# A change to a kernel

A Trainium2 kernel in raw Bass. Each change is traced through the code before it is run; then its result is given, and at the end why.

## The inputs

The reference program's inputs, by name, type and shape:

~~~text
x: float32 [4, 256, 256]
ctx_512: float32 [4, 256, 64]
L0_attn_Wq: float32 [256, 256]
L0_attn_bq: float32 [256]
L0_attn_Wk: float32 [256, 256]
L0_attn_bk: float32 [256]
L0_attn_Wv: float32 [256, 256]
L0_attn_bv: float32 [256]
L0_attn_Wo: float32 [256, 256]
L0_attn_bo: float32 [256]
L0_xattn_Wq: float32 [64, 64]
L0_xattn_Wk: float32 [64, 64]
L0_xattn_gamma_raw: float32 []
L0_ffn_router_w: float32 [8, 256]
L0_ffn_gate_up_proj: float32 [8, 256, 1024]
L0_ffn_down_proj: float32 [8, 512, 256]
L0_ffn_shared_gate_w: float32 [256, 512]
L0_ffn_shared_up_w: float32 [256, 512]
L0_ffn_shared_down_w: float32 [512, 256]
L1_attn_slope_rate: float32 [16, 1, 1]
L1_attn_w_qkv: float32 [6144, 256]
L1_attn_w_gate: float32 [2048, 256]
L1_attn_w_out: float32 [256, 2048]
L1_attn_norm_w: float32 [2048]
L1_xattn_W: float32 [1, 128]
L1_xattn_b: float32 [1]
L1_ffn_Wg: float32 [2, 256]
L1_ffn_W0a: float32 [512, 256]
L1_ffn_b0a: float32 [512]
L1_ffn_W0b: float32 [256, 512]
L1_ffn_b0b: float32 [256]
L1_ffn_W1a: float32 [512, 256]
L1_ffn_b1a: float32 [512]
L1_ffn_W1b: float32 [256, 512]
L1_ffn_b1b: float32 [256]
~~~

## The kernel

This version passes the check below. Parts that the changes do not touch are left out, as marked.

~~~python
from contextlib import ExitStack
import concourse.bass as bass
from concourse import mybir
from concourse.alu_op_type import AluOpType as ALU
ACT = mybir.ActivationFunctionType
F32 = mybir.dt.float32
F32R = mybir.dt.float32r
U32 = mybir.dt.uint32
I32 = mybir.dt.int32
X = mybir.AxisListType.X
P = 128
B, S, E = 4, 256, 256
T = B * S // P
TB = S // P
K = E // P
# ... lines 16 to 19 left out
NEXP, FI = 8, 512
FB = FI // P
NSLOT = T + NEXP - 1
HALF = B * S // 2
H1, D1 = 16, 128
# ... lines 25 to 28 left out
ds = bass.ds
class Chain:
    def __init__(self, eng, sem, base=0):
        self.eng, self.sem, self.base, self.n = eng, sem, base, 0
    def __call__(self, ins):
        ins.then_inc(self.sem, 1)
        self.n += 1
        self.eng.wait_ge(self.sem, self.base + self.n)
# ... lines 37 to 43 stand in the diff
        cursor = [base]
        def sb(name, shape, dt=F32):
            n = 4
            for s in shape[1:]:
                n *= s
# ... lines 49 to 54 left out
        banks = ctx.enter_context(nc.psum_tensor("banks", [P, 8, 512], F32))
# ... lines 56 to 64 left out
        before = sb("before", [P, P])
        ones = sb("ones", [P, P])
# ... lines 67 to 121 left out
        head_raw = sb("head_raw", [P, 2, K, 3 * D1])
        v_raw = sb("v_raw", [P, K, 2 * D1])
        dn = sb("dn", [P, NEXP, FB, E])
        sd = sb("sd", [P, FB, E])
        hT = sb("hT", [P, FB, HALF])
        gate = sb("gate", [P, 2, HALF])
        xg = sb("xg", [P, 3, E])
# ... lines 129 to 131 left out
        rhT = sb("rhT", [P, 2, FB, P])
        yb = sb("yb", [P, 2, E])
        at_yg = cursor[0]
        yg = sb("yg", [P, T, E])
# ... lines 136 to 147 left out
        slot = sb("slot", [P, T], U32)
        cmp = sb("cmp", [P, NEXP, T])
        cmp2 = sb("cmp2", [1, NSLOT + 1, NEXP])
        tilef = sb("tilef", [1, NSLOT + 1])
        tile_expert = sb("tile_expert", [1, NSLOT + 1], I32)
# ... lines 153 to 156 left out
        wh = sb("wh", [P, 2, K, 3 * D1], F32R)
        wl = sb("wl", [P, 2, K, 3 * D1], F32R)
        vh = sb("vh", [P, K, 2 * D1], F32R)
        vl = sb("vl", [P, K, 2 * D1], F32R)
        cursor[0] = at_g
        heads = sb("heads", [P, H1, B * S])
        cursor[0] = at_c + K * 8 * D1 * 4
# ... lines 164 to 168 left out
        vd = sb("vd", [P, T, 2 * D1])
        gd = sb("gd", [P, 2, B * S])
        wo = sb("wo", [P, H1, E])
# ... lines 172 to 183 left out
        facol = sb("facol", [P, 2 * FB])
        assert cursor[0] <= at_q + 8 * B * S * 4
        cursor[0] = at_c + K * 8 * D1 * 4
        fb = sb("fb", [P, 2, FB, E])
# ... lines 188 to 195 left out
        f0 = sb("f0", [P, 2, FB, S])
        f1 = sb("f1", [P, 2, FB, S])
# ... lines 198 to 205 left out
        tile_no = sb("tile_no", [1, NSLOT + 1])
# ... lines 207 to 209 left out
        slopes = sb("slopes", [P, H1])
        nw = sb("nw", [P, H1])
# ... lines 212 to 223 left out
        var_ready, rstd_ready, xn_ready = sem("var_ready"), sem("rstd_ready"), sem("xn_ready")
# ... lines 225 to 238 left out
        sgu_ready, sgate_ready, sh_ready, sdown_ready, sdown_added = (sem(n) for n in ("sgu_ready", "sgate_ready", "sh_ready", "sdown_ready", "sdown_added"))
        scattered = sem("scattered")
        xg_in = [sem(f"xg_in{i}") for i in range(3)]
        y_stored = [sem(f"y_stored{i}") for i in range(2)]
        yg_in = [sem(f"yg_in{b}") for b in range(B)]
        xg_turned, xgT_out, gu_done, rgate_ready, rh_ready, rh_turned, rhT_out, y_ready, y_out = (
            sem(n) for n in ("xg_turned", "xgT_out", "gu_done", "rgate_ready", "rh_ready", "rh_turned", "rhT_out", "y_ready", "y_out"))
        yg_added = sem("yg_added")
        head_in = [sem(f"head_in{i}") for i in range(2)]
        slopes_in, nw_in, wo_in, late_in, fb_in = sem("slopes_in"), sem("nw_in"), sem("wo_in"), sem("late_in"), sem("fb_in")
        whi_ready, vhi_ready, v_split = sem("whi_ready"), sem("vhi_ready"), sem("v_split")
        v_in = sem("v_in")
        w_split, distance_ready, slopes_negated, powers_ready, decay_ready = (
            sem(n) for n in ("w_split", "distance_ready", "slopes_negated", "powers_ready", "decay_ready"))
# ... lines 253 to 256 left out
        wo_scaled, ms_ready, rms_step, rms_ready, y1_ready, y1_added = (
            sem(n) for n in ("wo_scaled", "ms_ready", "rms_step", "rms_ready", "y1_ready", "y1_added"))
# ... lines 259 to 265 left out
        done, out_done = sem("done"), sem("out_done")
# ... lines 267 to 269 left out
        TOPK_DONE = (24, 42, 55, 66, 76)
        STEPS = B * H0
        TAIL = 5
        SCORE_BANKS = (0, 1, 6)
        def norm_bank(n):
# ... lines 275 to 280 stand in the diff
            return b - 1 if rest == 0 and 1 <= b <= B else None
        block = ctx.enter_context(nc.Block())
        def flat(ap):
            return ap.rearrange("p a b -> p (a b)")
        @block.sync
        def _(sp):
# ... lines 287 to 290 left out
                sp.dma_start(x[:, TB * b:TB * b + TB, :], xv[b]).then_inc(x_in[b], 16)
            for w in range(4):
                sp.dma_start(aw[:, w, :, :], a["aw"][w].rearrange("(k p) n -> p k n", p=P)).then_inc(aw_in[w], 16)
            sp.dma_start(bcol[:], a["abcol"]).then_inc(small_in, 16)
# ... lines 295 to 300 stand in the diff
            sp.dma_start(shared_raw[:, 0], a["sg"].rearrange("(k p) n -> p k n", p=P)).then_inc(shared_in, 16)
            sp.dma_start(shared_raw[:, 1], a["su"].rearrange("(k p) n -> p k n", p=P)).then_inc(shared_in, 16)
            sp.wait_ge(consts, 1)
            for j in range(NSLOT):
                sp.dma_start(sorted_in[j * P:(j + 1) * P, :], zero_row[:]).then_inc(zeroed, 16)
            sp.wait_ge(wo_ready, B)
            sp.wait_ge(adj_summed, B)
            for e in range(NEXP - 3, NEXP):
                sp.dma_start(gu[:, e], a["gu"][e].rearrange("(k p) n -> p k n", p=P)).then_inc(gu_in, 16)
# ... lines 310 to 333 stand in the diff
                sp.dma_start(head_raw[:, i], a["heads"][ds(h, 1)].rearrange("o p k n -> p (o k) n")).then_inc(head_in[i], 16)
            def load_v(h):
                if not isinstance(h, int) or h >= 2:
                    sp.wait_ge(v_split, h)
                pair_no = h // 2
                sp.dma_start(v_raw[:], a["vpairs"][ds(pair_no, 1)].rearrange("o p k n -> p (o k) n")).then_inc(v_in, 16)
# ... lines 340 to 345 stand in the diff
            with sp.Fori(2, H1 - 1, 2) as h:
                load_head(h, 0)
                load_v(h)
                load_head(h + 1, 1)
            sp.wait_ge(masked_ready, 2 * H1)
            sp.dma_start(ex[:], a["ex"]).then_inc(late_in, 16)
            sp.dma_start(eb[:], a["eb"].broadcast_to([P, 1])).then_inc(late_in, 16)
# ... lines 353 to 355 left out
            sp.wait_ge(head_ready, 2 * H1)
            sp.wait_ge(head_out, 2 * H1)
            for i in range(2):
                sp.dma_start(fa[:, i], a["fa"][i].rearrange("(k p) n -> p k n", p=P)).then_inc(fa_in[i], 16)
# ... lines 360 to 370 stand in the diff
                sp.dma_start(ov[b], x[:, TB * b:TB * b + TB, :]).then_inc(out_done, 16)
            sp.wait_ge(out_done, 16 * B)
        @block.gpsimd
        def _(pool):
            step = Chain(pool, const_step)
            step(pool.memset(ones[:], 1.0))
            pool.memset(mhalf[:], -0.5)
            pool.memset(zero_row[:], 0.0)
            pool.affine_select(ident[:], ones[:], [[-1, P]], ALU.is_equal, 0.0, base=0, channel_multiplier=1)
            step(pool.memset(headmask[:], -1.0 / D0 ** 0.5))
            step(pool.affine_select(headmask[:], headmask[:], [[-D0, HB]], ALU.is_ge, 0.0, base=0, channel_multiplier=1))
# ... lines 382 to 384 left out
            pool.iota(tile_no[:], [[1, NSLOT + 1]], base=0, channel_multiplier=0, allow_small_or_imprecise_dtypes=True)
            step(pool.memset(notfirst[:], 1.0))
            pool.memset(notfirst[:, :, 0:1], 0.0)
            pool.affine_select(before[:], ones[:], [[1, P]], ALU.is_gt, 0.0, base=0, channel_multiplier=-1)\
                .then_inc(consts, 1)
            step(pool.iota(span[:], [[-1, S]], base=P, channel_multiplier=1, allow_small_or_imprecise_dtypes=True))
            pool.affine_select(span[:], span[:], [[-1, S]], ALU.is_ge, BIG, base=P, channel_multiplier=1)\
                .then_inc(span_ready, 1)
            def root(n, slot):
                pool.wait_ge(var_ready, n + 1)
                pool.tensor_tensor(rstd[:, slot], ve[:, slot], mhalf[:], ALU.pow).then_inc(rstd_ready, 1)
            root(0, 0)
            root(1, 1)
            root(2, 0)
            root(3, 1)
# ... lines 400 to 403 left out
            step(pool.tensor_copy(rwh[:], rw[:]))
            pool.tensor_tensor(rwl[:], rw[:], rwh[:].bitcast(F32), ALU.subtract).then_inc(rw_split, 1)
            def split_shared(i):
                w, part, k = i // (2 * K), i // K % 2, i % K
                hi, lo = ((sgh, sgl), (suh, sul))[w]
                if part == 0:
                    pool.tensor_tensor(hi[:, k], shared_raw[:, w, k], ones[:, 0:1].broadcast_to([P, FI]), ALU.mult)\
# ... lines 411 to 415 left out
            def roots_of(b, n):
                pool.wait_ge(var_ready, b * 2 + B + 1 + n)
                pool.tensor_tensor(rstd[:, 0], ve[:, 0], mhalf[:], ALU.pow).then_inc(rstd_ready, 1)
            for n in range(STEPS + TAIL):
                b, h = divmod(n, H0)
                if n < STEPS:
# ... lines 422 to 424 left out
                    pool.tensor_tensor(qm[:, n % QM, :], qT[:, h // HB, ds(b * S, S)],
                                       headmask[:, h % HB:h % HB + 1].broadcast_to([P, S]), ALU.mult)\
# ... lines 427 to 441 left out
            roots_of(B - 1, 1)
            pool.wait_ge(zeroed, 16 * NSLOT)
            pool.wait_ge(slot_ready, 1)
            for t in range(T):
# ... lines 446 to 465 stand in the diff
                    if h == 0:
                        pool.wait_ge(sdown_ready, B)
# ... lines 468 to 483 stand in the diff
                for half in range(2):
                    pool.wait_ge(squared, 2 * h + half + 1)
                    pool.tensor_tensor(square_sum[:, half], square_sum[:, half], squares[:, half], ALU.add)\
# ... lines 487 to 508 stand in the diff
                add_squares(h)
                split_head(h + 3, 1)
                add_squares(h + 1)
            add_squares(H1 - 2)
            add_squares(H1 - 1)
            pool.wait_ge(rms_step, 1)
            pool.memset(rhalf[:], -0.5).then_inc(rms_step, 1)
            pool.wait_ge(rms_step, 2)
            pool.tensor_tensor(rms[:], ms[:], rhalf[:], ALU.pow).then_inc(rms_ready, 1)
            for i in range(2):
# ... lines 519 to 530 stand in the diff
        @block.vector
        def _(dve):
            ln = Chain(dve, ln_step)
            def norm_stats(link, src, slot, n_sem=var_ready):
                for t in range(TB):
                    last = dve.bn_stats(stats[:, slot, t, :], src[t])
                link(last)
                for t in range(TB):
                    last = dve.bn_aggr(mv[:, slot, t, :], stats[:, slot, t, :])
                link(last)
                dve.tensor_scalar(ve[:, slot, :], mv[:, slot, :, 1], EPS, None, ALU.add).then_inc(var_ready, 1)
            def normalise(dst, src, slot):
                for t in range(TB):
                    last = dve.tensor_scalar(dst[t], src[t], mv[:, slot, t, 0:1], rstd[:, slot, t:t + 1],
                                             ALU.subtract, ALU.mult)
                return last
            def tiles(buf, b):
                return [buf[:, TB * b + t, :] for t in range(TB)]
# ... lines 549 to 564 left out
            def topk_parts(first, last):
                for r in range(first, last):
                    topk_part(*divmod(r, TOPK_PARTS))
            for b in range(B + 1):
                if b < B:
                    dve.wait_ge(x_in[b], 16)
                    norm_stats(ln, tiles(x, b), b % 2)
                if b >= 1:
                    dve.wait_ge(rstd_ready, b)
                    normalise(tiles(xn, b - 1), tiles(x, b - 1), (b - 1) % 2).then_inc(xn_ready, TB)
            dve.wait_ge(small_in, 48)
            low_part(0, 0)
            for b in range(B):
                if b + 1 < B:
                    low_part(b + 1, b + 1)
                topk_parts(TOPK_DONE[0] * b // B, TOPK_DONE[0] * (b + 1) // B)
# ... lines 581 to 586 stand in the diff
            gs(dve.reciprocal(gam[:, 2:3], gam[:, 1:2]))
            dve.tensor_scalar(gam[:, 1:2], gam[:, 2:3], -1.0, 1.0, ALU.mult, ALU.add)
            gs(dve.tensor_scalar(gam[:, 3:4], gam[:, 2:3], 0.25, None, ALU.mult))
            def reached_threshold(b):
                at = (TOPK - 1) % 8
# ... lines 592 to 596 left out
            def sparse_adjacency(b):
                dve.wait_ge(mask_step, b + 1)
                dve.wait_ge(tanh_ready, b + 1)
                dve.scalar_tensor_tensor(flat(adj[:]), flat(tanh_sim[:]), 1.0, flat(mask[:]), ALU.add, ALU.mult)\
                    .then_inc(adj_ready, 1)
            def epilogue(b, part, link):
                xb = x[:, ds(b * TB, TB), :]
                if part == "heads":
# ... lines 605 to 607 left out
                    dve.tensor_tensor(on[:].rearrange("p t (h d) -> p (t h) d", h=H0),
                                      ps[4 + b % 2][:].rearrange("p (a d) -> p a d", d=D0),
                                      flat(prec[:]).unsqueeze(2).broadcast_to([P, TB * H0, D0]),
                                      ALU.mult).then_inc(o_out, 1)
# ... lines 612 to 622 left out
                elif part == "statistics":
                    norm_stats(link, [x[:, ds(b * TB + t, 1), :] for t in range(TB)], 0)
                elif part == "norm":
                    dve.wait_ge(rstd_ready, b * 2 + B + 1)
                    link(normalise([on[:, t, :] for t in range(TB)], [x[:, ds(b * TB + t, 1), :] for t in range(TB)], 0))
                elif part == "add norm":
                    link(dve.scalar_tensor_tensor(xb, on[:], gam[:, 1:2], xb, ALU.mult, ALU.add))
                elif part == "add adjacency":
                    link(dve.scalar_tensor_tensor(xb, adj_sum[:], gam[:, 3:4], xb, ALU.mult, ALU.add))
                else:
                    dve.wait_ge(rstd_ready, b * 2 + B + 2)
                    normalise([xn[:, ds(b * TB + t, 1), :] for t in range(TB)],
                              [x[:, ds(b * TB + t, 1), :] for t in range(TB)], 0).then_inc(xn_ready, TB)
            def shared_hidden(i):
                dve.wait_ge(sgate_ready, i + 1)
                wait_past(dve, sdown_ready, (i // FB) * 2)
                dve.tensor_tensor(hT[:, i % FB, :], ps[2 + 2 * (i % 2)][:], gate[:, i % 2, :], ALU.mult)\
                    .then_inc(sh_ready, 1)
            def shared_added(b):
                dve.wait_ge(sdown_ready, b + 1)
# ... lines 643 to 645 left out
            for n in range(STEPS + TAIL):
# ... lines 647 to 663 left out
                if h < H0 - 2:
                    first, n_rounds = TOPK_DONE[b], TOPK_DONE[b + 1] - TOPK_DONE[b]
                    topk_parts(first + n_rounds * h // (H0 - 2), first + n_rounds * (h + 1) // (H0 - 2))
# ... lines 667 to 673 left out
            shared_hidden(0)
            low_part(2 * B - 2, B - 2)
            epilogue(B - 1, "adjacency", link)
            shared_hidden(1)
            for part in ("residual", "statistics", "norm", "add norm", "add adjacency", "statistics"):
                epilogue(B - 1, part, link)
            shared_hidden(2)
            epilogue(B - 1, "third norm", link)
            shared_hidden(3)
# ... lines 683 to 690 left out
            link(dve.tensor_tensor(hit[:], lg[:], toplg[:].unsqueeze(2).broadcast_to([P, T, NEXP]), ALU.is_equal))
            link(dve.tensor_tensor(hit[:], hit[:], rev[:].unsqueeze(1).broadcast_to([P, T, NEXP]), ALU.mult))
            link(dve.tensor_reduce(which[:], hit[:], X, ALU.max))
            dve.tensor_tensor(onehot[:].rearrange("p e t -> p t e"), rev[:].unsqueeze(1).broadcast_to([P, T, NEXP]),
                              which[:].unsqueeze(2).broadcast_to([P, T, NEXP]), ALU.is_equal).then_inc(onehot_ready, 1)
            dve.wait_ge(counts_ready, 1)
            total = ps[0][:, 128:128 + T * NEXP]
            link(dve.tensor_tensor_scan(flat(upto[:]), flat(notfirst[:]), total, 0.0, ALU.mult, ALU.add))
            link(dve.tensor_tensor(flat(place[:]), flat(upto[:]), total, ALU.subtract))
            link(dve.tensor_tensor(flat(place[:]), ps[0][:, 64:64 + T * NEXP], flat(place[:]), ALU.add))
            link(dve.tensor_tensor(cmp[:], upto[:, :, T - 1:T].broadcast_to([P, NEXP, T]),
                                   steps128[:].unsqueeze(1).broadcast_to([P, NEXP, T]), ALU.is_gt))
            link(dve.tensor_reduce(ntiles[:], cmp[:], X, ALU.add))
            link(dve.tensor_tensor_scan(ends[:], ones[:, 0:NEXP], ntiles[:], 0.0, ALU.mult, ALU.add))
            link(dve.tensor_tensor(starts[:], ends[:], ntiles[:], ALU.subtract))
            link(dve.scalar_tensor_tensor(place[:], starts[:].unsqueeze(2).broadcast_to([P, NEXP, T]), float(P), place[:],
                                          ALU.mult, ALU.add))
            link(dve.tensor_tensor(place[:], place[:], onehot[:], ALU.mult))
            link(dve.tensor_reduce(slotf[:], place[:].rearrange("p e t -> p t e"), X, ALU.add))
            dve.tensor_copy(slot[:], slotf[:]).then_inc(slot_ready, 1)
            link(dve.tensor_tensor(cmp2[:], ends[0:1, :].unsqueeze(1).broadcast_to([1, NSLOT + 1, NEXP]),
                                   tile_no[:].unsqueeze(2).broadcast_to([1, NSLOT + 1, NEXP]), ALU.is_le))
            link(dve.tensor_reduce(tilef[:], cmp2[:], X, ALU.add))
# ... lines 714 to 720 stand in the diff
                wait_past(dve, rh_turned, j - 1)
                dve.tensor_tensor(rh[:, j % 2], ps[2 + 4 * (j % 2)][:], rgate[:, j % 2], ALU.mult).then_inc(rh_ready, 1)
            def routed_out(j):
                dve.wait_ge(y_ready, j + 1)
                wait_past(dve, y_stored[j % 2], 16 * (j // 2))
                dve.tensor_copy(yb[:, j % 2, :], ps[4][:, 0:E]).then_inc(y_out, 1)
            for j in range(NSLOT + 2):
                if j < NSLOT:
# ... lines 729 to 734 stand in the diff
            def late_norm(n, stage, residual):
                for b in range(B + 1):
                    if b < B:
                        residual(b)
                        norm_stats(ln3, tiles(x, b), b % 2)
                    if b >= 1:
                        dve.wait_ge(rstd_ready, n + b)
                        normalise(tiles(xn, b - 1), tiles(x, b - 1), (b - 1) % 2).then_inc(xn_ready, TB)
                    if b >= 2:
                        low_part(stage * B + b - 2, b - 2)
                low_part(stage * B + B - 1, B - 1)
            def add_routed(b):
                dve.wait_ge(yg_in[b], 16 * TB)
                dve.wait_ge(sdown_added, b + 1)
# ... lines 749 to 761 stand in the diff
                    dve.wait_ge(scores_ready, 2 * h + p + 1)
                    wait_past(dve, head_ready, 2 * h + p - 1)
                    dve.tensor_tensor(masked[:, p], banks[:, 4:6, 0:S + P],
                                      decay[:, ds(h, 1), :].broadcast_to([P, TB, S + P]), ALU.mult).then_inc(masked_ready, 1)
            def gate_head(h, i):
                dve.wait_ge(gd_out, h + 1)
                for p in range(2):
                    dve.wait_ge(head_ready, 2 * h + p + 1)
                    dve.scalar_tensor_tensor(heads[:, ds(h, 1), p * HALF:(p + 1) * HALF], gd[:, i, p * HALF:(p + 1) * HALF],
                                             1.0, ps[6 + p][:], ALU.add, ALU.mult).then_inc(head_out, 1)
# ... lines 772 to 783 left out
            dve.tensor_scalar(ms[:], ps[2][:, 0:T], 1.0 / (H1 * D1), 1e-6, ALU.mult, ALU.add).then_inc(rms_step, 1)
            dve.wait_ge(late_in, 48)
            dve.tensor_scalar(wj[:], ones[0:C, :], ex[:, 1:2], None, ALU.mult).then_inc(ex_ready, 1)
# ... lines 787 to 789 left out
            l45 = Chain(dve, ln45_step)
            def add_linear(b):
                dve.wait_ge(y1_ready, b + 1)
                for t in range(TB):
                    last = dve.scalar_tensor_tensor(x[:, TB * b + t, :], ps[b % 2][:, t * E:(t + 1) * E],
# ... lines 795 to 805 stand in the diff
                xb = x[:, TB * b:TB * b + TB, :]
# ... lines 807 to 821 stand in the diff
                for m in range(FB):
                    last = dve.tensor_scalar(f1[:, b % 2, m, :], ps[4 + m // 2][:, (m % 2) * S:(m % 2 + 1) * S],
                                             facol[:, FB + m:FB + m + 1], 0.0, ALU.add, ALU.max)
                last.then_inc(f1_out, 1)
            def combine(b):
                link = Chain(dve, f_step, 3 * b)
                dve.wait_ge(f_ready, 2 * b + 2)
                brow2 = fbrow[:, 0:1, :].broadcast_to([P, TB, E]), fbrow[:, 1:2, :].broadcast_to([P, TB, E])
                link(dve.tensor_tensor(y0[:], ps[2][:].rearrange("p (t e) -> p t e", t=TB), brow2[0], ALU.add))
                link(dve.tensor_tensor(y1[:], ps[3][:].rearrange("p (t e) -> p t e", t=TB), brow2[1], ALU.add))
                for t in range(TB):
                    last = dve.scalar_tensor_tensor(x[:, TB * b + t, :], y0[:, t, :], choice[:, t, 0:1],
                                                    x[:, TB * b + t, :], ALU.mult, ALU.add)
                link(last)
                for t in range(TB):
                    last = dve.scalar_tensor_tensor(x[:, TB * b + t, :], y1[:, t, :], choice[:, t, 1:2],
                                                    x[:, TB * b + t, :], ALU.mult, ALU.add)
                last.then_inc(x_final, 1)
            def choose(b):
# ... lines 841 to 845 left out
                ch(dve.tensor_scalar(choice[:, :, 1:2], choice[:, :, 0:1], -1.0, 1.0, ALU.mult, ALU.add))
            for b in range(B):
                add_linear(b)
                norm_stats(l45, tiles(x, b), b % 2)
                add_pair(b)
                norm_stats(l45, tiles(x, b), b % 2)
                dve.wait_ge(rstd_ready, 4 * B + 2 * b + 2)
                normalise(tiles(xn, b), tiles(x, b), b % 2).then_inc(xn_ready, TB)
# ... lines 854 to 864 left out
        def _(act):
            def high_part(n, b):
                act.wait_ge(xT_ready, n + 1)
                act.activation(xh[:, :, b * S:(b + 1) * S], ps[norm_bank(n)][:].rearrange("p (k s) -> p k s", k=K), ACT.Copy)\
                    .then_inc(xh_ready, 1)
            def distances(first, last):
                for h in range(first, last):
                    act.activation(alibi[:, h, :], span[:], ACT.Copy, scale=SLOPES[h]).then_inc(alibi_ready, 1)
            act.wait_ge(span_ready, 1)
            distances(0, 8)
            for i, dst in enumerate((cQ, cQ, cK, cK)):
                act.wait_ge(ctx_qk, i + 1)
                act.activation(dst[:, (i % 2) * 512:(i % 2) * 512 + 512], ps[3 + i][0:C, :], ACT.Copy)\
                    .then_inc(ctx_qk_out, 1)
            def weight_high(w):
                act.wait_ge(aw_in[w], 16)
                act.activation(awh[:, w], aw[:, w], ACT.Copy).then_inc(awh_ready, 1)
# ... lines 882 to 893 left out
            for i in range(B):
                act.wait_ge(sim_ready, i + 1)
                act.activation(sim[:, TB * i:TB * i + TB, :], ps[3 + i][:].rearrange("p (t s) -> p t s", t=TB), ACT.Copy,
# ... lines 897 to 903 left out
            def oT_high(b):
                act.wait_ge(oT_ready, b + 1)
                act.activation(flat(oh[:]), ps[7][:], ACT.Copy).then_inc(oh_ready, 1)
            def shared_gate(i):
                act.wait_ge(sgu_ready, i + 1)
                wait_past(act, sh_ready, i - 1)
                act.activation(gate[:, i % 2, :], ps[1 + 2 * (i % 2)][:], ACT.Silu).then_inc(sgate_ready, 1)
            for n in range(STEPS + TAIL):
# ... lines 912 to 925 left out
                if 3 <= n < STEPS + 3:
                    act.wait_ge(pT_ready, n - 2)
                    wait_past(act, pv_ready, n - 4)
                    act.activation(prT[:, (n - 3) % 2, :], ps[2 + (n - 3) % 2][:, 0:3 * P], ACT.Copy).then_inc(pT_out, 1)
# ... lines 930 to 932 left out
            shared_gate(0)
            oT_high(B - 1)
            high_part(2 * B - 2, B - 2)
            for i in range(1, FB):
                shared_gate(i)
            act.wait_ge(logits_ready, 1)
            act.activation(lgT[:, 0:HALF], ps[0][0:NEXP, :], ACT.Copy).then_inc(lgT_out, 1)
            high_part(2 * B - 1, B - 1)
            act.wait_ge(top_ready, 1)
            act.activation(score[:], toplg[:], ACT.Sigmoid).then_inc(score_ready, 1)
# ... lines 943 to 949 stand in the diff
                wait_past(act, gu_done, j - 1)
                act.activation(xgT[:, j % 2].rearrange("p k r -> p (k r)"), ps[0][:, 0:E], ACT.Copy).then_inc(xgT_out, 1)
            def routed_gate(j):
                act.wait_ge(gu_done, j + 1)
                wait_past(act, rh_ready, j - 1)
                act.activation(rgate[:, j % 2], ps[1 + 4 * (j % 2)][:], ACT.Silu).then_inc(rgate_ready, 1)
            def turned_hidden(j):
                act.wait_ge(rh_turned, j + 1)
                wait_past(act, y_ready, j - 1)
                act.activation(flat(rhT[:, j % 2]), ps[3 + 4 * (j % 2)][:], ACT.Copy).then_inc(rhT_out, 1)
            turned_rows(0)
            for j in range(NSLOT + 1):
                if j < NSLOT:
                    routed_gate(j)
                if j + 1 < NSLOT:
# ... lines 965 to 976 stand in the diff
                pair_a, pair_b = banks[:, 0:2, :], banks[:, 2:4, :]
                if what == "q":
                    act.wait_ge(qd_ready, h + 1)
                    wait_past(act, scores_ready, 2 * h - 2)
# ... lines 981 to 1020 left out
            unit(H1 - 2, 0)
            square(H1 - 1, 0)
            square(H1 - 1, 1)
            act.wait_ge(si_out, 1)
            for t in range(T):
# ... lines 1026 to 1033 stand in the diff
            for b in range(B):
                act.wait_ge(up_ready, 2 * b + 1)
                wait_past(act, f_ready, 2 * b - 3)
                for m in range(FB):
# ... lines 1038 to 1041 left out
        def _(pe):
            def product3(dst, lh, ll, rh, rl, first, last):
                pe.matmul(dst, lh, rh, start=first, stop=False)
# ... lines 1045 to 1144 left out
            def shared_up(i):
                half, m = divmod(i, FB)
                cols, mc = slice(half * HALF, (half + 1) * HALF), slice(m * P, (m + 1) * P)
                wait_past(pe, sh_ready, i - 1)
                for bank, hi, lo in ((1, sgh, sgl), (2, suh, sul)):
                    for k in range(K):
                        last = product3(ps[bank + 2 * (i % 2)][:], hi[:, k, mc], lo[:, k, mc], xh[:, k, cols], xl[:, k, cols],
                                        k == 0, k == K - 1)
                last.then_inc(sgu_ready, 1)
            def shared_down(half):
                pe.wait_ge(sd_in, 16)
                pe.wait_ge(sh_ready, FB * (half + 1))
                for b in range(2):
                    wait_past(pe, sdown_added, 2 * half)
                    for t in range(TB):
                        tc = slice((b * TB + t) * P, (b * TB + t + 1) * P)
                        for m in range(FB):
                            last = pe.matmul(ps[5 + b][:, t * E:(t + 1) * E], hT[:, m, tc], sd[:, m, :],
                                             start=(m == 0), stop=(m == FB - 1))
                    last.then_inc(sdown_ready, 1)
# ... lines 1165 to 1179 left out
            shared_up(0)
# ... lines 1181 to 1183 left out
            shared_up(1)
            heads_out(B - 1)
            shared_up(2)
            shared_up(3)
# ... lines 1188 to 1200 left out
            for t in range(T):
                last = pe.transpose(ps[0][:, t * NEXP:(t + 1) * NEXP], lgT[:, t * P:(t + 1) * P], ident[0:NEXP, 0:NEXP])
            last.then_inc(logits_ready, 1)
            pe.wait_ge(onehot_ready, 1)
# ... lines 1205 to 1211 stand in the diff
                if j == 0:
                    pe.wait_ge(slot_ready, 1)
                wait_past(pe, xgT_out, j)
                for k in range(K):
                    last = pe.transpose(ps[0][:, k * P:(k + 1) * P], xg[:, j % 3, k * P:(k + 1) * P], ident[:])
                last.then_inc(xg_turned, 1)
# ... lines 1218 to 1229 left out
            def turn_hidden(j):
                pe.wait_ge(rh_ready, j + 1)
                wait_past(pe, rhT_out, j - 1)
                for m in range(FB):
                    last = pe.transpose(ps[3 + 4 * (j % 2)][:, m * P:(m + 1) * P], rh[:, j % 2, m * P:(m + 1) * P], ident[:])
                last.then_inc(rh_turned, 1)
            def down(j, e):
                pe.wait_ge(rhT_out, j + 1)
                wait_past(pe, y_out, j)
# ... lines 1239 to 1245 stand in the diff
            turn_rows(0)
            experts = {}
            for j in range(NSLOT + 2):
                if j < NSLOT:
                    experts[j] = gate_up(j)
                if j + 1 < NSLOT:
                    turn_rows(j + 1)
                if 1 <= j <= NSLOT:
# ... lines 1254 to 1262 stand in the diff
            def project_head(h, i, what):
                c = "qkg".index(what) * D1
                if what == "q":
                    pe.wait_ge(w_split, h + 1)
# ... lines 1267 to 1277 left out
                for half in range(2):
                    hc = slice(half * HALF, (half + 1) * HALF)
                    for k in range(K):
                        last = product3(ps[dst + half][:], wh[:, i, k, c:c + D1], wl[:, i, k, c:c + D1],
                                        xh[:, k, hc], xl[:, k, hc], k == 0, k == K - 1)
                last.then_inc(s_, 1)
            def project_v(h, u):
# ... lines 1285 to 1289 left out
                for t in range(4):
                    tc = slice((4 * u + t) * P, (4 * u + t + 1) * P)
                    for k in range(K):
                        last = product3(ps[t // 2][:, (t % 2) * 2 * D1:(t % 2 + 1) * 2 * D1], xh[:, k, tc], xl[:, k, tc],
                                        vh[:, k, :], vl[:, k, :], k == 0, k == K - 1)
# ... lines 1295 to 1305 left out
            def head_pair(h, i, p):
# ... lines 1307 to 1309 left out
                for j in range(2):
                    t = (2 * p + j) * TB
                    pe.matmul(ps[6 + p][:, j * S:(j + 1) * S], vd[:, t, i * D1:(i + 1) * D1], masked[:, p, j, 0:S], start=True, stop=False)
                    last = pe.matmul(ps[6 + p][:, j * S + P:(j + 1) * S], vd[:, t + 1, i * D1:(i + 1) * D1], masked[:, p, j, S:S + P],
# ... lines 1314 to 1344 left out
            pe.wait_ge(wo_scaled, 1)
            pe.wait_ge(head_out, 2 * H1)
            pe.wait_ge(gd_out, H1)
            def project_heads(b):
                wait_past(pe, y1_added, b - 1)
                for t in range(TB):
                    tc = slice((TB * b + t) * P, (TB * b + t + 1) * P)
                    for h in range(H1):
                        last = pe.matmul(ps[b % 2][:, t * E:(t + 1) * E], heads[:, h, tc], wo[:, h, :],
# ... lines 1354 to 1357 left out
            for t in range(T):
                last = pe.matmul(ps[2][:, t:t + 1], flat(square_sum[:])[:, t * P:(t + 1) * P], ones[:, 0:1], start=True, stop=True)
# ... lines 1360 to 1362 left out
                last = pe.matmul(ps[3][:, t:t + 1], ctx2[:, t * P:(t + 1) * P], ex[:, 0:1], start=True, stop=True)
            last.then_inc(pair_ready, 1)
            for b in range(B):
                pe.matmul(ps[4 + b // 2][:, (b % 2) * S:(b % 2 + 1) * S], wj[:], ctx2[:, b * S:(b + 1) * S],
# ... lines 1367 to 1376 stand in the diff
            pe.wait_ge(pair_out, T)
            pe.wait_ge(fa_split, 2)
            pe.wait_ge(fg_split, 1)
            pe.wait_ge(fb_in, 32)
# ... lines 1381 to 1387 left out
            def up(b):
                cols = slice(b * S, (b + 1) * S)
                for i, s_free in enumerate((f0_out, f1_out)):
                    wait_past(pe, s_free, b)
                    for m in range(FB):
# ... lines 1393 to 1397 left out
            def down_experts(b):
                for i, (f, s_out) in enumerate(((f0, f0_out), (f1, f1_out))):
                    pe.wait_ge(s_out, b + 1)
                    wait_past(pe, x_final, b)
                    for t in range(TB):
                        tc = slice(t * P, (t + 1) * P)
                        for m in range(FB):
                            last = pe.matmul(ps[2 + i][:, t * E:(t + 1) * E], f[:, b % 2, m, tc], fb[:, i, m, :],
                                             start=(m == 0), stop=(m == FB - 1))
# ... lines 1407 to 1413 left out
def kernel(**inputs):
# ... lines 1415 to 1421 left out
    w = g["L1_attn_w_qkv"].reshape(H1, 3, D1, E)
    wg = g["L1_attn_w_gate"].reshape(H1, 1, D1, E)
    heads = np.concatenate([w[:, :2], wg], axis=1)
    arrays = {
# ... lines 1426 to 1428 left out
        "abcol": np.concatenate([cols(g["L0_attn_bq"]), cols(g["L0_attn_bk"])], axis=1),
        "abrow": np.stack([g["L0_attn_bv"], g["L0_attn_bo"]]),
        "xw": np.stack([g["L0_xattn_Wq"].T, g["L0_xattn_Wk"].T], axis=1),
# ... lines 1432 to 1438 left out
        "slopes": g["L1_attn_slope_rate"].reshape(1, H1),
        "heads": heads.reshape(H1, 3 * D1, K, P).transpose(0, 3, 2, 1),
        "vpairs": w[:, 2].reshape(H1 // 2, 2 * D1, K, P).transpose(0, 3, 2, 1),
        "nw": cols(g["L1_attn_norm_w"]),
        "wo": g["L1_attn_w_out"].T.reshape(H1, D1, E).transpose(1, 0, 2),
# ... lines 1444 to 1448 left out
        "facol": np.concatenate([cols(g["L1_ffn_b0a"]), cols(g["L1_ffn_b1a"])], axis=1),
# ... lines 1450 to 1456 left out
    sorted_in = nc.dram_tensor("sorted_in", (NSLOT * P, E), F32).ap()
    sorted_out = nc.dram_tensor("sorted_out", (NSLOT * P, E), F32).ap()
    decoder(nc, aps, sorted_in, sorted_out, out)
    return run_bass_kernel_spmd(nc, [arrays], core_ids=[0]).results[0]["out"]
~~~

## The check

Each version is built for the chip and then run in the instruction-level simulator with its race detector on. The run must end, and the outputs must be finite and agree with the reference within bounds. A version can fail by a data race, a semaphore race, a deadlock, NaN or inf, wrong values, a read of memory that it has not written, or a refusal by the build. The simulator fills memory that was never written with NaN and refuses most reads of bytes that still belong to an earlier tile. The race detector takes semaphore waits and drains, with what follows from them, as order. Queue order serves between TensorE's matmuls and transposes, except in the row-tile case below; on another engine it does not order a compute instruction's write after an earlier compute instruction's read, whatever the distance. It also counts as data races, when nothing orders them, two engines on one PSUM bank and 32-partition quadrant, reads included; two matmuls from different row tiles of one tiling mode into one bank and quadrant; and two Pool instructions in which different Q7 cores both read or both write the same 16 partitions, the cores being counted from each operand's start partition. A wait on an engine's compute instruction covers its earlier compute instructions. Most reads of SBUF or PSUM bytes last written under another tensor's name are refused, padding included.

## Change 1, to the kernel above

~~~diff
--- before.py
+++ after.py
@@ -37,7 +37,7 @@
 def wait_past(eng, sem, value):
     if not isinstance(value, int) or value > 0:
         eng.wait_ge(sem, value)
-def decoder(nc, a, sorted_in, sorted_out, out, STOP=9):
+def decoder(nc, a, sorted_in, sorted_out, out):
     ctx = ExitStack()
     with ctx:
         base = -(-nc.sbuf_base // 64) * 64
@@ -275,6 +275,7 @@
             return 6 if n == 2 * B - 2 else 7
         EPILOGUE = ((7, "heads"), (9, "low"), (11, "adjacency"), (13, "residual"), (14, "statistics"), (16, "norm"),
                     (17, "add norm"), (18, "add adjacency"), (19, "statistics"), (22, "third norm"))
+        BEFORE = 2
         SLOPES = [2.0 ** (-0.5 * (i + 1)) for i in range(H0)]
         def batch_at(n, offset):
             b, rest = divmod(n - offset, H0)
@@ -295,6 +296,8 @@
             sp.dma_start(brow[:], a["abrow"].rearrange("(o r) n -> o r n", o=1).broadcast_to([P, 2, E])).then_inc(small_in, 16)
             sp.dma_start(gam[:, 0:1], a["gamma"].broadcast_to([P, 1])).then_inc(small_in, 16)
             sp.dma_start(rw[:], a["rw"]).then_inc(rw_in, 16)
+            sp.dma_start(slopes[:], a["slopes"].broadcast_to([P, H1])).then_inc(slopes_in, 16)
+            sp.dma_start(nw[:], a["nw"]).then_inc(nw_in, 16)
             for e in range(NEXP - 3):
                 sp.dma_start(gu[:, e], a["gu"][e].rearrange("(k p) n -> p k n", p=P)).then_inc(gu_in, 16)
             sp.wait_ge(v_ready, B)
@@ -310,24 +313,6 @@
             sp.dma_start(sd[:], a["sd"].rearrange("(f p) n -> p f n", p=P)).then_inc(sd_in, 16)
             for e in range(NEXP):
                 sp.dma_start(dn[:, e], a["dn"][e].rearrange("(f p) n -> p f n", p=P)).then_inc(dn_in, 16)
-            def load_tile(j):
-                wait_past(sp, xg_turned, j - 2)
-                sp.dma_start(xg[:, j % 3, :], sorted_in[j * P:(j + 1) * P, :]).then_inc(xg_in[j % 3], 16)
-            sp.wait_ge(scattered, 16 * T)
-            for j in range(3):
-                load_tile(j)
-            for j in range(NSLOT):
-                if j + 3 < NSLOT:
-                    load_tile(j + 3)
-                sp.wait_ge(y_out, j + 1)
-                sp.dma_start(sorted_out[j * P:(j + 1) * P, :], yb[:, j % 2, :]).then_inc(y_stored[j % 2], 16)
-            if STOP <= 3:
-                sp.wait_ge(done, 1)
-                sp.dma_start(out.rearrange("b (t p) e -> p (b t) e", p=P), x[:]).then_inc(out_done, 16)
-                sp.wait_ge(out_done, 16)
-                return
-            sp.dma_start(slopes[:], a["slopes"].broadcast_to([P, H1])).then_inc(slopes_in, 16)
-            sp.dma_start(nw[:], a["nw"]).then_inc(nw_in, 16)
             def load_head(h, i):
                 if not isinstance(h, int) or h >= 2:
                     sp.wait_ge(w_split, h - 1)
@@ -340,6 +325,17 @@
             load_head(0, 0)
             load_v(0)
             load_head(1, 1)
+            def load_tile(j):
+                wait_past(sp, xg_turned, j - 2)
+                sp.dma_start(xg[:, j % 3, :], sorted_in[j * P:(j + 1) * P, :]).then_inc(xg_in[j % 3], 16)
+            sp.wait_ge(scattered, 16 * T)
+            for j in range(3):
+                load_tile(j)
+            for j in range(NSLOT):
+                if j + 3 < NSLOT:
+                    load_tile(j + 3)
+                sp.wait_ge(y_out, j + 1)
+                sp.dma_start(sorted_out[j * P:(j + 1) * P, :], yb[:, j % 2, :]).then_inc(y_stored[j % 2], 16)
             sp.wait_ge(yg_added, B)
             sp.wait_ge(xl_ready, 3 * B)
             sp.dma_start(wo[:], a["wo"]).then_inc(wo_in, 16)
@@ -360,11 +356,6 @@
             sp.dma_start(fg[:], a["fg"]).then_inc(fg_in, 16)
             sp.dma_start(facol[:], a["facol"]).then_inc(facol_in, 16)
             sp.dma_start(fbrow[:], a["fbrow"].rearrange("(o r) n -> o r n", o=1).broadcast_to([P, 2, E])).then_inc(facol_in, 16)
-            if STOP < 6:
-                sp.wait_ge(done, 1)
-                sp.dma_start(out.rearrange("b (t p) e -> p (b t) e", p=P), x[:]).then_inc(out_done, 16)
-                sp.wait_ge(out_done, 16)
-                return
             ov = out.rearrange("b (t p) e -> b p t e", p=P)
             for b in range(B):
                 sp.wait_ge(x_final, b + 1)
@@ -446,20 +437,22 @@
                 pool.wait_ge(xs_ready, t + 1)
                 pool.indirect_dma_start(out=sorted_in, out_offset=bass.IndirectOffsetOnAxis(ap=slot[:, t:t + 1], axis=0),
                                         in_=xn[:, t, :], in_offset=None).then_inc(scattered, 16)
-            for i in range(2):
-                pool.wait_ge(y_stored[i], 16 * ((NSLOT + 1 - i) // 2))
-            for t in range(T):
-                pool.indirect_dma_start(out=yg[:, t, :], out_offset=None, in_=sorted_out,
-                                        in_offset=bass.IndirectOffsetOnAxis(ap=slot[:, t:t + 1], axis=0))\
-                    .then_inc(yg_in[t // TB], 16)
-            if STOP <= 3:
-                return
             pool.wait_ge(y_ready, NSLOT)
             pool.iota(distance[:, 0:S], [[1, S]], base=0, channel_multiplier=-1, allow_small_or_imprecise_dtypes=True)
             step(pool.iota(distance[:, S:S + P], [[1, P]], base=0, channel_multiplier=-1, allow_small_or_imprecise_dtypes=True))
             pool.tensor_scalar(distance[:], distance[:], 0.0, None, ALU.max).then_inc(distance_ready, 1)
-            for b in range(B):
-                root(3 * B + b, b % 2)
+            for i in range(2):
+                pool.wait_ge(y_stored[i], 16 * ((NSLOT + 1 - i) // 2))
+            def gather(first, last):
+                for t in range(first, last):
+                    pool.indirect_dma_start(out=yg[:, t, :], out_offset=None, in_=sorted_out,
+                                            in_offset=bass.IndirectOffsetOnAxis(ap=slot[:, t:t + 1], axis=0))\
+                        .then_inc(yg_in[t // TB], 16)
+            gather(0, 4)
+            root(3 * B, 0)
+            gather(4, 6)
+            root(3 * B + 1, 1)
+            gather(6, T)
             def split_head(h, i):
                 if isinstance(h, int) and h < 2:
                     pool.wait_ge(head_in[i], 16)
@@ -468,16 +461,18 @@
                 else:
                     pool.wait_ge(head_in[i], 8 * (h - i) + 16)
                     pool.wait_ge(gd_ready, h - 1)
-                pool.tensor_tensor(wh[:, i].rearrange("p k n -> p (k n)"), head_raw[:, i].rearrange("p k n -> p (k n)"),
-                                   ones[:, 0:1].broadcast_to([P, K * 3 * D1]), ALU.mult).then_inc(whi_ready, 1)
+                if not isinstance(h, int) or h > 0:
+                    pool.tensor_tensor(wh[:, i].rearrange("p k n -> p (k n)"), head_raw[:, i].rearrange("p k n -> p (k n)"),
+                                       ones[:, 0:1].broadcast_to([P, K * 3 * D1]), ALU.mult).then_inc(whi_ready, 1)
                 pool.wait_ge(whi_ready, h + 1)
                 pool.tensor_tensor(wl[:, i], head_raw[:, i], wh[:, i].bitcast(F32), ALU.subtract).then_inc(w_split, 1)
             def split_v(h):
                 pool.wait_ge(v_in, 8 * h + 16)
                 if not isinstance(h, int) or h >= 2:
                     pool.wait_ge(vd_ready, h)
-                pool.tensor_tensor(vh[:].rearrange("p k n -> p (k n)"), v_raw[:].rearrange("p k n -> p (k n)"),
-                                   ones[:, 0:1].broadcast_to([P, K * 2 * D1]), ALU.mult).then_inc(vhi_ready, 2)
+                if not isinstance(h, int) or h > 0:
+                    pool.tensor_tensor(vh[:].rearrange("p k n -> p (k n)"), v_raw[:].rearrange("p k n -> p (k n)"),
+                                       ones[:, 0:1].broadcast_to([P, K * 2 * D1]), ALU.mult).then_inc(vhi_ready, 2)
                 pool.wait_ge(vhi_ready, h + 2)
                 pool.tensor_tensor(vl[:], v_raw[:], vh[:].bitcast(F32), ALU.subtract).then_inc(v_split, 2)
             def add_squares(h):
@@ -487,22 +482,24 @@
                         .then_inc(square_added, 1)
             split_head(0, 0)
             split_v(0)
-            split_head(1, 1)
+            root(3 * B + 2, 0)
+            root(3 * B + 3, 1)
             pool.wait_ge(powers_ready, H1)
             pool.affine_select(decay[:, :, 0:S], decay[:, :, 0:S], [[0, H1], [1, S]], ALU.is_ge, 0.0, base=0, channel_multiplier=-1)
             pool.affine_select(decay[:, :, S:S + P], decay[:, :, S:S + P], [[0, H1], [1, P]], ALU.is_ge, 0.0, base=0,
                                channel_multiplier=-1).then_inc(decay_ready, 1)
+            split_head(1, 1)
             pool.wait_ge(xl_ready, 3 * B)
             step(pool.memset(square_sum[:], 0.0))
-            pool.wait_ge(wo_in, 16)
-            pool.wait_ge(nw_in, 16)
-            step(pool.tensor_scalar(nw[:], nw[:], 0.5, None, ALU.mult))
-            pool.tensor_tensor(wo[:], wo[:], nw[:].unsqueeze(2).broadcast_to([P, H1, E]), ALU.mult).then_inc(wo_scaled, 1)
             split_head(2, 0)
             split_v(2)
             add_squares(0)
             split_head(3, 1)
             add_squares(1)
+            pool.wait_ge(wo_in, 16)
+            pool.wait_ge(nw_in, 16)
+            step(pool.tensor_scalar(nw[:], nw[:], 0.5, None, ALU.mult))
+            pool.tensor_tensor(wo[:], wo[:], nw[:].unsqueeze(2).broadcast_to([P, H1, E]), ALU.mult).then_inc(wo_scaled, 1)
             with pool.Fori(2, H1 - 2, 2) as h:
                 split_head(h + 2, 0)
                 split_v(h + 2)
@@ -519,12 +516,10 @@
                 pool.wait_ge(fa_in[i], 16)
                 step(pool.tensor_copy(fah[:, i], fa[:, i]))
                 pool.tensor_tensor(fal[:, i], fa[:, i], fah[:, i].bitcast(F32), ALU.subtract).then_inc(fa_split, 1)
-            if STOP == 4:
-                return
             for b in range(B):
                 root(4 * B + 2 * b, b % 2)
                 root(4 * B + 2 * b + 1, b % 2)
-                if b == 0 and STOP > 5:
+                if b == 0:
                     pool.wait_ge(fg_in, 16)
                     step(pool.tensor_copy(fgh[:], fg[:]))
                     pool.tensor_tensor(fgl[:], fg[:], fgh[:].bitcast(F32), ALU.subtract).then_inc(fg_split, 1)
@@ -581,6 +576,8 @@
                 dve.wait_ge(v_ready, b + 1)
                 dve.tensor_tensor(v[:, TB * b:TB * b + TB, :], ps[2][:].rearrange("p (t e) -> p t e", t=TB),
                                   brow[:, 0:1, :].broadcast_to([P, TB, E]), ALU.add).then_inc(v_out, 1)
+            dve.wait_ge(slopes_in, 16)
+            dve.tensor_scalar(slopes[:], slopes[:], -1.0, None, ALU.mult).then_inc(slopes_negated, 1)
             gs = Chain(dve, gam_step, 1)
             dve.wait_ge(gam_step, 1)
             gs(dve.tensor_scalar(gam[:, 1:2], gam[:, 1:2], 1.0, None, ALU.add))
@@ -714,7 +711,7 @@
             dve.tensor_scalar(tile_expert[:], tilef[:], float(NEXP - 1), None, ALU.min).then_inc(tile_ready, 1)
             shared_added(0)
             shared_added(1)
-            for i in range(FB, 2 * FB):
+            for i in range(FB, FB + BEFORE):
                 shared_hidden(i)
             def routed_hidden(j):
                 dve.wait_ge(rgate_ready, j + 1)
@@ -729,6 +726,8 @@
                     routed_hidden(j)
                 if j >= 2:
                     routed_out(j - 2)
+            for i in range(FB + BEFORE, 2 * FB):
+                shared_hidden(i)
             shared_added(2)
             shared_added(3)
             ln3 = Chain(dve, ln3_step)
@@ -749,13 +748,6 @@
                 dve.tensor_tensor(x[:, TB * b:TB * b + TB, :], x[:, TB * b:TB * b + TB, :],
                                   yg[:, TB * b:TB * b + TB, :], ALU.add).then_inc(yg_added, 1)
                 dve.wait_ge(yg_added, b + 1)
-            if STOP == 3:
-                for b in range(B):
-                    add_routed(b)
-                dve.drain().then_inc(done, 1)
-                return
-            dve.wait_ge(slopes_in, 16)
-            dve.tensor_scalar(slopes[:], slopes[:], -1.0, None, ALU.mult).then_inc(slopes_negated, 1)
             late_norm(3 * B, 2, add_routed)
             def mask_scores(h, i):
                 for p in range(2):
@@ -795,11 +787,6 @@
                                                     rms[:, TB * b + t:TB * b + t + 1], x[:, TB * b + t, :], ALU.mult, ALU.add)
                 last.then_inc(y1_added, 1)
                 dve.wait_ge(y1_added, b + 1)
-            if STOP == 4:
-                for b in range(B):
-                    add_linear(b)
-                dve.drain().then_inc(done, 1)
-                return
             def add_pair(b):
                 dve.wait_ge(rstd_ready, 4 * B + 2 * b + 1)
                 l45(normalise(tiles(xn, b), tiles(x, b), b % 2))
@@ -807,15 +794,6 @@
                 l45(dve.scalar_tensor_tensor(xb, xn[:, TB * b:TB * b + TB, :], 1.0 - 0.6, xb, ALU.mult, ALU.add))
                 dve.wait_ge(pair_out, TB * b + TB)
                 l45(dve.scalar_tensor_tensor(xb, pair[:, TB * b:TB * b + TB, :], 0.6, xb, ALU.mult, ALU.add))
-            if STOP == 5:
-                for b in range(B):
-                    add_linear(b)
-                    norm_stats(l45, tiles(x, b), b % 2)
-                    add_pair(b)
-                    norm_stats(l45, tiles(x, b), b % 2)
-                    dve.wait_ge(rstd_ready, 4 * B + 2 * b + 2)
-                dve.drain().then_inc(done, 1)
-                return
             def relu_hidden(b):
                 dve.wait_ge(up_ready, 2 * b + 2)
                 wait_past(dve, f_ready, 2 * b - 2)
@@ -943,7 +921,7 @@
             act.wait_ge(score_ready, 1)
             for t in range(T):
                 act.activation(xn[:, t, :], xn[:, t, :], ACT.Copy, scale=score[:, t:t + 1]).then_inc(xs_ready, 1)
-            for i in range(FB, 2 * FB):
+            for i in range(FB, FB + BEFORE):
                 shared_gate(i)
             def turned_rows(j):
                 act.wait_ge(xg_turned, j + 1)
@@ -965,12 +943,17 @@
                     turned_rows(j + 1)
                 if j >= 1:
                     turned_hidden(j - 1)
-            if STOP == 3:
-                return
+            for i in range(FB + BEFORE, 2 * FB):
+                shared_gate(i)
             act.wait_ge(slopes_negated, 1)
             act.wait_ge(distance_ready, 1)
             for h in range(H1):
                 act.activation(decay[:, h, :], distance[:], ACT.Exp, scale=slopes[:, h:h + 1]).then_inc(powers_ready, 1)
+            act.wait_ge(sdown_ready, B)
+            act.wait_ge(head_in[0], 16)
+            act.activation(wh[:, 0], head_raw[:, 0], ACT.Copy).then_inc(whi_ready, 1)
+            act.wait_ge(v_in, 16)
+            act.activation(vh[:], v_raw[:], ACT.Copy).then_inc(vhi_ready, 2)
             for b in range(B):
                 high_part(2 * B + b, b)
             def evacuate(h, i, what):
@@ -1026,8 +1009,6 @@
                 act.wait_ge(pair_ready, 3 + 2 * (t // (2 * TB)))
                 act.activation(pair[:, t, :], ps[4 + t // (2 * TB)][:, (t // TB % 2) * S:(t // TB % 2 + 1) * S], ACT.Sigmoid,
                                bias=si[:, t:t + 1]).then_inc(pair_out, 1)
-            if STOP < 6:
-                return
             for b in range(B):
                 high_part(3 * B + b, b)
             act.wait_ge(facol_in, 32)
@@ -1205,7 +1186,7 @@
             pe.matmul(ps[0][:, 64:64 + T * NEXP], before[:], flat(onehot[:]), start=True, stop=True)
             pe.matmul(ps[0][:, 128:128 + T * NEXP], ones[:], flat(onehot[:]), start=True, stop=True).then_inc(counts_ready, 1)
             shared_down(0)
-            for i in range(FB, 2 * FB):
+            for i in range(FB, FB + BEFORE):
                 shared_up(i)
             def turn_rows(j):
                 pe.wait_ge(xg_in[j % 3], 16 * (j // 3 + 1))
@@ -1239,7 +1220,7 @@
                 for m in range(FB):
                     last = pe.matmul(ps[4][:, 0:E], rhT[:, j % 2, m, :], dn[:, ds(e, 1), m, :], start=(m == 0), stop=(m == FB - 1))
                 last.then_inc(y_ready, 1)
-            pe.wait_ge(sh_ready, 2 * FB)
+            pe.wait_ge(sh_ready, FB + BEFORE)
             pe.wait_ge(tile_ready, 1)
             pe.wait_ge(gu_in, 16 * NEXP)
             pe.wait_ge(dn_in, 16 * NEXP)
@@ -1254,9 +1235,11 @@
                     turn_hidden(j - 1)
                 if j >= 2:
                     down(j - 2, experts.pop(j - 2))
+            for i in range(FB + BEFORE, 2 * FB):
+                if i % 2:
+                    pe.wait_ge(y_out, NSLOT)
+                shared_up(i)
             shared_down(1)
-            if STOP == 3:
-                return
             for b in range(B):
                 transpose_norm(2 * B + b, b)
             pe.wait_ge(xl_ready, 3 * B)
@@ -1367,10 +1350,8 @@
                           start=True, stop=True).then_inc(pair_ready, 1)
             for b in range(1, B):
                 project_heads(b)
-                if b >= 1 and STOP >= 6:
+                if b >= 1:
                     transpose_norm(3 * B + b - 1, b - 1)
-            if STOP < 6:
-                return
             transpose_norm(4 * B - 1, B - 1)
             pe.wait_ge(xl_ready, 4 * B)
             pe.wait_ge(y1_added, B)
~~~

### Trace

1. The hunks in order.
 - `STOP` goes from the signature and `BEFORE = 2` appears.
 - SP: `slopes` and `nw` load early; the first `load_head`/`load_v` calls (`head_raw`, `v_raw`) move ahead of the `xg` loads; STOP exits go.
 - Pool: `distance` moves before the `y_stored` waits; the gathers are split 4/2/2 around `root(12)` and `root(13)`; `wh` for h=0 and `vh` for pair 0 are no longer written by Pool; `root(14)` and `root(15)` follow `split_v(0)`; `split_head(1, 1)` moves behind `decay_ready`; scaling of `wo` moves after `add_squares(1)`.
 - DVE: `slopes` is negated early; shared units 6, 7 come after the routed loop.
 - ACT: the same two gates move; ACT writes `wh[:, 0]` and `vh`.
 - PE: `shared_up(6)`, `shared_up(7)` move after the routed loop, and the wait becomes `sh_ready >= FB + BEFORE`.

2. Constants: T=8, TB=2, FB=4, NSLOT=15, B=4. Units 4 and 5 run before routing on all three engines, so `sh_ready` reaches 6. The PE wait `pe.wait_ge(sh_ready, FB + BEFORE)` is 6 and is met.

3. Do shared units 6 and 7 collide with routed banks? Unit i uses banks 1, 2 when even and 3, 4 when odd. Routed readers use banks 1, 2 for even j and 5, 6 for odd j, 3 or 7 for turned hidden, 4 for y, 0 for turned rows. The last routed user of banks 1, 2 is j=14. `turn_hidden(14)` on PE waits `rh_ready >= 15`; DVE read `ps[2]` there, after `rgate_ready` 15, which covers ACT's read of `ps[1]`. So `shared_up(6)`, later on PE, finds both free. For unit 7, bank 3 was last read by `turned_hidden(14)`; `down(14)` waits `rhT_out >= 15`. Bank 4 was last read by `routed_out(14)`; `pe.wait_ge(y_out, NSLOT)` on odd i closes it. Unit 7 against unit 5 in the same banks: `wait_past(pe, sh_ready, 6)`.

4. Buffers of the moved units. `gate[:, i % 2]` is guarded by `wait_past(act, sh_ready, i - 1)`: 5 and 6. `hT[:, 2]` and `hT[:, 3]` need `sdown_ready >= 2`, delivered by `shared_down(0)` before routing. `shared_down(1)` waits `sh_ready >= 8` and `sdown_added >= 2`; routed readers of banks 5, 6 ended at j=13, covered by `turn_hidden(13)`. The engine orders agree: PE down(14), up 6, up 7; ACT turned_hidden(14), gates 6, 7; DVE routed_out(14), hidden 6, 7, then added 2, 3. No cycle there.

5. The moved units also read `sgh`, `sgl`, `suh`, `sul`, `xh` and `xl` later than before. `xh` is next written by `high_part(8)`, which waits for a transpose that PE issues after `shared_down(1)`; `xl` follows `xh_ready`. For the shared weights the new concurrent writers include Pool's `distance` after `y_ready >= 15`, and the gathers into `yg` after `y_stored`. ACT's `decay` follows gate 7 on ACT, hence `sgu_ready` 8. Could `distance` or `yg` lie over `sgh`? The address of `distance` and the base of the shared weights are in omitted lines. What is printed: `head_raw` through `yg` are allocated in a run, and already in the earlier version `dn`, `sd`, `hT` and `xg` are filled without a wait for all `shared_up` calls, so those do not overlap the weights. Nothing printed shows an overlap for the other two. `decay` against `gate`, read by hidden 7, has the same omitted address.

6. Early loads. `slopes` and `nw` are declared beside `tile_no`, which Pool fills near the start and DVE reads late; three lines between are omitted, and no reuse is printed. DVE waits `slopes_in >= 16` before the in-place multiply, and SP issues that load before its wait on `v_ready`, so DVE cannot starve it. ACT reads `slopes` after `slopes_negated`.

7. `head_raw` and `v_raw` now land after `wo_ready` and `adj_summed`, with the `dn` loads. They sit just below `dn` in the same run, and `dn` already relies on those waits. What occupied those exact bytes before is omitted. No printed later reader is known to be damaged. `v_raw`, `head_raw` and `dn` are distinct.

8. ACT as producer of `wh[:, 0]`. It waits `sdown_ready >= 4` and `head_in[0] >= 16`; Pool then waits `whi_ready >= 1`. Is Pool's next increment ordered against ACT's? Pool issues h=1's write only after passing `whi_ready >= 1`, so the count 2 is unambiguous. `vhi_ready` gets 2 from ACT, Pool waits 2, and the next Pool increment makes 4 for h=2, as `h + 2` asks. PE waits `w_split`/`v_split`, which follow Pool's waits, so ACT's writes are ordered before the reads.

9. Refill hazard: does `load_head(2, 0)` overwrite `head_raw[:, 0]` under ACT, or raise `head_in[0]` past ACT's wait? SP waits `w_split >= 1`; that increment is on Pool's `wl`, issued after `whi_ready >= 1`, which is ACT's completion. `load_v(2)` waits `v_split >= 2` with the same chain. Pool's later write of `wh[:, 0]` for h=2 waits `gd_ready >= 1`. Operands are legal: ACT copying fp32 SBUF into F32R is what `weight_high` does with `awh`, and shapes match.

10. Old bytes under `wh` and `vh`: Pool formerly wrote them after the `y_stored` waits, ACT now only after `sdown_ready` 4. If they overlay `yb`, the store of tile 14 could race. Their base is in lines 153 to 156, omitted. The four tensors total 6144+6144+2048+2048 = 16384 B, equal to four shared halves of 4096 B, and the `sdown_ready` guard would suit that; it is only a plausible reading. PE reads of the shared halves precede `sdown_ready` 4.

11. Gather and roots. `gather(0, 4)` fills `yg_in[0]` and `yg_in[1]` to 32 each. DVE `late_norm` b=0 adds and raises `var_ready` to 13; `root(12)` proceeds. b=1 raises 14 and waits `rstd_ready >= 13`. Pool's `gather(4, 6)` then serves b=2, `root(13)` needs 14, already coming; `gather(6, T)` serves b=3. No wait points backwards. Slot 0 is rewritten by `root(14)` after `var_ready` 15, which follows DVE's normalise of batch 0.

12. Does `split_head(0, 0)` before `root(14)` close a cycle? It needs ACT's `whi_ready`; ACT needs `slopes_negated` (early), `distance_ready` (before the gathers), `sdown_ready` 4 and loads already issued. PE supplies `sdown_ready` 4 with `sh_ready` 8 and `sdown_added` 2, all before `late_norm` on DVE. ACT reaches `high_part(8)` afterwards, and DVE's `low_part` follows. It closes.

13. Pool tail. `powers_ready` 16 is raised by ACT before the `wh` copy, so `decay_ready` comes. `split_head(2, 0)` needs `head_in[0] >= 32`; SP reaches its Fori after `yg_added` 4, `xl_ready` 12 and the `wo` load, none needing `wo_scaled`. The only printed wait on `wo_scaled` is PE's before `project_heads`, after all heads; `add_squares(0)` and `(1)` wait on head work only. `square_sum` is zeroed first behind `step`.

14. Scatter and gather of DRAM: `sorted_out` is read only after both `y_stored` totals, 16·8 and 16·7, matching 15 stores. `xg` loads keep `scattered >= 128`. Putting head loads first adds no wait, since h < 2 skips them.

15. Forecast: every printed chain closes. The riskiest new access is ACT's write of `wh[:, 0]`, ordered by `act.wait_ge(sdown_ready, B)` and handed over by `pool.wait_ge(whi_ready, h + 1)`. What remains is a possible alias in omitted addresses (`distance`, `yg` or `decay` under the later shared units, early `head_raw`), which would be a data race. A pass is more likely.

Verdict before the run: it passes the check (chance of passing: 72 in 100).

### Result

The version passed the check.

## Why change 1 passed

A near version failed with a data race:

~~~text
PsumBankConflict: PSUM bank conflict (core 0): DVE READ(banks) and the earlier PE WRITE(banks) both use PSUM bank 4, partitions 0-31, and nothing orders them: the earlier instruction is PE instruction #1119 and engine DVE is only synchronized with PE instructions through #1100.
Prior Instruction I-5517 :  PE Matmult out=[dt.float32@banks_set+2048:[[4096, 128], [1, 512]]] in=[dt.float32r@xh_51_set+512:[[2048, 128], [1, 512]], dt.float32r@suh_72_set+384:[[1024, 128], [1, 128]]] start_tensor_calc=True stop_tensor_calc=False tile_size=(128, 128) tile_position=(0, 0) 
[cut]
~~~

From that version to this one:

~~~diff
--- before.py
+++ after.py
@@ -1237,4 +1237,6 @@
                     down(j - 2, experts.pop(j - 2))
             for i in range(FB + BEFORE, 2 * FB):
+                if i % 2:
+                    pe.wait_ge(y_out, NSLOT)
                 shared_up(i)
             shared_down(1)
~~~

The easiest place to break was PSUM bank 4, once shared units 6 and 7 moved behind the routed loop. Unit i writes `ps[bank + 2 * (i % 2)]` for banks 1 and 2, so unit 7 writes banks 3 and 4. The last routed read of bank 4 is `dve.tensor_copy(yb[:, j % 2, :], ps[4][:, 0:E])` for j = 14. `wait_past(pe, sh_ready, i - 1)` asks only for 6, already reached before the loop, and `down(14)` waits only for `y_out` 14. `pe.wait_ge(y_out, NSLOT)`, taken for odd i, makes PE wait for that fifteenth copy.

The near version lacks exactly that wait. Its message shows a PE write to bank 4 reading `suh` at offset 384 (m = 3) and `xh` at offset 512 (second half), which is unit 7. The reader is likely `routed_out(14)`. The counts fit three matmuls per `product3`: #1100 ends `down(14)`, unit 6 takes 12, bank 3 of unit 7 takes 6, and #1119 is the first into bank 4.

The deciding rule is the checker's: two engines on one bank and quadrant need an order. The Trainium skill's PSUM page says such an overlap raises `PSUM_COLLISION` on trn2.

Banks 1 and 2 are free through `rh_ready` 15 in `turn_hidden(14)`, and bank 3 through `rhT_out` 15 in `down(14)`.

The trace in hindsight. Step 3 decided it: it named `routed_out(14)` as the last reader of bank 4 and closed it with `pe.wait_ge(y_out, NSLOT)`, the line the near version lacks. Step 15 called ACT's write of `wh[:, 0]` the riskiest access; the near run points to bank 4, which step 3 had covered.

Steps 5, 6, 7 and 10 left open the addresses of `distance`, `yg`, `decay`, `slopes`, `head_raw`, `v_raw` and `wh`; the pass settles these as no fault that the checker finds. Step 8 relied on a PE wait on `v_split` in left-out lines, and step 9 on the dtype of `awh`, also left out. The recounts hold: `y_stored` totals 16·8 and 16·7, 16384 bytes for the four split tensors, and `head_in[0]` 32 for h = 2.

To carry over. When matmuls move behind a loop that shares their PSUM banks, find the last reader of each bank in that loop and the wait that covers its final trip; a semaphore count already reached before the loop does not cover it.
